# A change to a kernel

A Trainium2 kernel in Tile for eight cores. Each change is traced through the code before it is run; then its result is given, and at the end why.

## The inputs

From the reference program:

~~~python
kernel_name = 'mk_recurrent_d1_jaxref_r4_b4a310'
~~~

The reference program's inputs, by name, type and shape, before any split over the cores:

~~~text
L0_attn_x: bfloat16 [8, 512, 512]
L0_attn_Wq: bfloat16 [512, 512]
L0_attn_Wk: bfloat16 [512, 512]
L0_attn_Wv: bfloat16 [512, 512]
L0_attn_Wo: bfloat16 [512, 512]
L0_ffn_w_fc: bfloat16 [2048, 512]
L0_ffn_w_proj: bfloat16 [512, 2048]
~~~

## The kernel

This version passes the check below.

~~~python
import math
import ml_dtypes
import numpy as np
from concourse import mybir
from concourse.libnrt import PhysicalAddress, get_dma_mask_from_physical, logical_to_physical_core_id
BF = mybir.dt.bfloat16
F32 = mybir.dt.float32
ALU = mybir.AluOpType
ACTF = mybir.ActivationFunctionType
AX = mybir.AxisListType
CORES = ("core_a", "core_b", "hbm")
def input_shard_spec():
    return {
        "L0_attn_x": (CORES, None, None),
        "L0_attn_Wv": (CORES, None),
        "L0_attn_Wo": (CORES, None),
        "L0_ffn_w_fc": (CORES, None),
        "L0_ffn_w_proj": (None, CORES),
    }
def _consts():
    p = np.arange(128)
    t = np.arange(512)
    j = (p % 32) // 2
    inv = np.exp(-math.log(10000.0) * (2.0 * j) / 32.0)
    ang = t[None, :] * inv[:, None]
    rot = np.zeros((128, 128), np.float32)
    for k in range(0, 128, 2):
        rot[k + 1, k] = -1.0
        rot[k, k + 1] = 1.0
    table = np.concatenate([np.cos(ang), np.sin(ang), rot], axis=1)
    return np.eye(128).astype(ml_dtypes.bfloat16), table.astype(ml_dtypes.bfloat16)
def kernel(tc, ins, outs):
    nc = tc.nc
    out = outs[0]
    S = 512
    ET = mybir.EngineType
    x_d = ins["L0_attn_x"][:, :, :].rearrange("b (t p) d -> p (b t) d", p=128)
    w_d = [ins["L0_attn_W" + n][:, :].rearrange("(o p) i -> p o i", p=128) for n in "qk"]
    fc_d = ins["L0_ffn_w_fc"][:, :].rearrange("(o p) i -> p o i", p=128)
    pj_d = ins["L0_ffn_w_proj"][:, :].rearrange("(o p) f -> p o f", p=128)
    id_np, table_np = _consts()
    id_d = nc.inline_tensor(id_np, name="identity")
    cst_d = nc.inline_tensor(table_np, name="rope_table")
    with (
        tc.sbuf_pool(name="big", bufs=1) as big,
        tc.sbuf_pool(name="work", bufs=2) as work,
        tc.sbuf_pool(name="pp", bufs=4) as pp,
        tc.psum_pool(name="ps_s", bufs=2) as ps_s,
        tc.psum_pool(name="ps_mm", bufs=1) as ps_mm,
        tc.psum_pool(name="ps_av", bufs=2) as ps_av,
    ):
        ident = big.tile([128, 128], BF, name="ident")
        x_sb = big.tile([128, 4, S], BF, name="x_sb")
        w_sb = [big.tile([128, 4, 512], BF, name="w_sb%d" % i) for i in range(2)]
        vo_sb = big.tile([128, 512], BF, name="vo_sb")
        allVO = big.tile([128, 8, 4, 128], BF, name="allVO")
        fc_sb = big.tile([128, 2, 512], BF, name="fc_sb")
        pj_sb = big.tile([128, 4, 256], BF, name="pj_sb")
        cst = big.tile([128, 1152], BF, name="cst")
        cos = cst[:, 0:512]
        sin = cst[:, 512:1024]
        rot = cst[:, 1024:1152]
        part_all = big.tile([128, 8, 2], F32, name="part_all")
        allF = big.tile([128, 8, 1024], BF, name="allF")
        allP = big.tile([128, 8, 1028], BF, name="allP")
        ev = [big.tile([128, 8, 512], BF, name="ev%d" % i) for i in range(3)]
        evh = [big.tile([128, 8, 256], BF, name="evh%d" % i) for i in range(2)]
        nc.scalar.preload_act_table_set("gelu_and_others")
        nc.sync.dma_start(out=ident[:], in_=id_d[:, :])
        for tt in range(4):
            nc.sync.dma_start(out=x_sb[:, tt, :], in_=x_d[:, tt, :])
        nc.sync.dma_start(out=w_sb[0][:], in_=w_d[0])
        nc.sync.dma_start(out=fc_sb[:], in_=fc_d)
        nc.sync.dma_start(out=pj_sb[:], in_=pj_d)
        nc.sync.dma_start(out=vo_sb[0:64, :], in_=ins["L0_attn_Wv"][:, :])
        nc.sync.dma_start(out=vo_sb[64:128, :], in_=ins["L0_attn_Wo"][:, :])
        nc.sync.dma_start(out=w_sb[1][:], in_=w_d[1])
        nc.sync.dma_start(out=cst[:], in_=cst_d[:, :])
        for e in evh:
            nc.vector.memset(e[:], 0.0)
        zero = big.tile([128, 128], BF, name="zero")
        nc.gpsimd.memset(zero[:], 0.0)
        mhalf = big.tile([128, 4], F32, name="mhalf")
        nc.gpsimd.memset(mhalf[:], -0.5)
        ones_f = big.tile([128, 128], F32, name="ones_f")
        nc.gpsimd.memset(ones_f[:], 1.0)
        ones_b = big.tile([128, 128], BF, name="ones_b")
        nc.gpsimd.memset(ones_b[:], 1.0)
        v_sb = big.tile([128, 4, 16, 33], BF, name="v_sb")
        nc.gpsimd.memset(v_sb[:, :, :, 32:33], 1.0)
        with (
            tc.collective(
                replica_groups=[list(range(8))],
                shared_outs=[part_all[:], allVO[:], allF[:], allP[:]] + [e[:] for e in ev + evh],
                sems=9,
            ) as cc,
            tc.manual_schedule(engines={ET.PE, ET.Activation, ET.DVE, ET.Pool}),
        ):
            sems = cc.sems
            def gather(k, dst, src):
                inc = cc.remote_dma_broadcast_einops(dst, src, remote_sem=sems[k], repeat="R p f -> S p R f")
                cc.wait_inc(sems[k], inc, acquire=[dst])
            stats = big.tile([128, 4, 6], F32, name="stats")
            mv = big.tile([128, 4, 2], F32, name="mv")
            ve2 = big.tile([128, 4], F32, name="ve2")
            rstd2 = big.tile([128, 4], F32, name="rstd2")
            ve1 = big.tile([128, 4], F32, name="ve1")
            rstd1 = big.tile([128, 4], F32, name="rstd1")
            cfac = big.tile([128, 4], F32, name="cfac")
            xf = big.tile([128, 4, S], BF, name="xf")
            xfT = big.tile([128, 4, S], BF, name="xfT")
            wTq = big.tile([128, 4, 512], BF, name="wTq")
            wTk = big.tile([128, 4, 512], BF, name="wTk")
            def ln_stats(tt):
                nc.vector.bn_stats(stats[:, tt, :], x_sb[:, tt, :])
                nc.vector.bn_aggr(mv[:, tt, :], stats[:, tt, :])
                nc.vector.tensor_scalar(ve2[:, tt : tt + 1], mv[:, tt, 1:2], 1.0 + 1e-6, 1e-11, ALU.mult, ALU.add)
                nc.gpsimd.tensor_tensor(rstd2[:, tt : tt + 1], ve2[:, tt : tt + 1], mhalf[:, tt : tt + 1], ALU.pow)
            nmr = big.tile([128, 4], F32, name="nmr")
            def ln_apply(tt, eng):
                if eng == "a":
                    col = slice(tt, tt + 1)
                    nc.gpsimd.tensor_tensor(nmr[:, col], mv[:, tt, 0:1], rstd2[:, col], ALU.mult)
                    nc.gpsimd.tensor_scalar(nmr[:, col], nmr[:, col], -1.0, None, ALU.mult)
                    nc.scalar.activation(xf[:, tt, :], x_sb[:, tt, :], ACTF.Identity, bias=nmr[:, col], scale=rstd2[:, col])
                    return
                nc.vector.tensor_scalar(xf[:, tt, :], x_sb[:, tt, :], mv[:, tt, 0:1], rstd2[:, tt : tt + 1], ALU.subtract, ALU.mult)
            def xf_transpose(tt):
                pt = ps_av.tile([128, 4, 128], BF, name="av")
                for ic in range(4):
                    nc.tensor.transpose(pt[:, ic, :], xf[:, tt, ic * 128 : (ic + 1) * 128], ident[:])
                return pt
            def w_transpose(src, half):
                pt = ps_mm.tile([128, 4, 256], BF, name="m%d" % half)
                for o in range(2):
                    for ic in range(4):
                        nc.tensor.transpose(pt[:, ic, o * 128 : (o + 1) * 128], src[:, half * 2 + o, ic * 128 : (ic + 1) * 128], ident[:])
                return pt
            def tok(tt):
                return slice(tt * 128, (tt + 1) * 128)
            warm = ps_s.tile([128, 2, 512], F32, name="s")
            for _ in range(36):
                nc.tensor.matmul(warm[:, 0, 0:128], zero[:], zero[:], start=True, stop=True)
            ln_stats(0)
            ln_stats(1)
            ln_apply(0, "a")
            ln_stats(2)
            ln_apply(1, "a")
            ln_stats(3)
            ln_apply(2, "v")
            ln_apply(3, "v")
            nc.gpsimd.tensor_scalar(ve1[:], mv[:, :, 1], 1e-5, None, ALU.add)
            nc.gpsimd.tensor_tensor(rstd1[:], ve1[:], mhalf[:], ALU.pow)
            nc.gpsimd.tensor_tensor(cfac[:], ve2[:], rstd2[:], ALU.mult)
            nc.gpsimd.tensor_tensor(cfac[:], cfac[:], rstd1[:], ALU.mult)
            xp = [xf_transpose(0)]
            nc.vector.tensor_copy(xfT[:, :, tok(0)], xp[0][:])
            wqp = [w_transpose(w_sb[0], 0)]
            nc.scalar.copy(wTq[:, :, 0:256], wqp[0][:])
            for tt in (1, 2, 3):
                xp.append(xf_transpose(tt))
                nc.vector.tensor_copy(xfT[:, :, tok(tt)], xp[tt][:])
            vop = ps_av.tile([128, 4, 128], BF, name="av")
            for ic in range(4):
                nc.tensor.transpose(vop[:, ic, :], vo_sb[:, ic * 128 : (ic + 1) * 128], ident[:])
            mineVO = big.tile([128, 512], BF, name="mineVO")
            nc.scalar.copy(mineVO[:], vop[:].rearrange("p a b -> p (a b)"))
            gather(7, allVO[:].rearrange("p r a b -> p r (a b)"), mineVO[:])
            part = big.tile([128, 2], F32, name="part")
            scr = work.tile([128, 1024], BF, name="scr")
            nc.scalar.activation(scr[:], fc_sb[:].rearrange("p a b -> p (a b)"), ACTF.Abs, accum_out=part[:, 0:1])
            scr = work.tile([128, 1024], BF, name="scr")
            nc.scalar.activation(scr[:], pj_sb[:].rearrange("p a b -> p (a b)"), ACTF.Abs, accum_out=part[:, 1:2])
            qkT = big.tile([128, 2, 4, S], BF, name="qkT")
            def qk(w, c0):
                ps = ps_s.tile([128, 2, 512], F32, name="s")
                wT = (wTq, wTk)[w]
                for k in range(2):
                    c = c0 + k
                    for ic in range(4):
                        nc.tensor.matmul(ps[:, k, :], wT[:, ic, c * 128 : (c + 1) * 128], xfT[:, ic, :], start=ic == 0, stop=ic == 3)
                raw = work.tile([128, 2, 512], BF, name="raw", bufs=3)
                nc.scalar.copy(raw[:], ps[:])
                return raw
            wqp.append(w_transpose(w_sb[0], 1))
            nc.vector.tensor_copy(wTq[:, :, 256:512], wqp[1][:])
            raw_q0 = qk(0, 0)
            pt = ps_av.tile([128, 512], F32, name="av")
            nc.tensor.matmul(pt[:, 0:2], ones_f[:], part[:], start=True, stop=True)
            partm = big.tile([128, 2], F32, name="partm")
            nc.vector.tensor_copy(partm[:], pt[:, 0:2])
            gather(0, part_all[:], partm[:])
            def diagonals(eng, col, n):
                dgs = []
                for k in range(n):
                    dg = work.tile([128, 128], F32, name="dg%d" % k, bufs=1)
                    eng.tensor_scalar(dg[:], ident[:], col[:, k : k + 1], None, ALU.mult)
                    dgs.append(dg)
                return dgs
            def row_broadcast(ps, dgs):
                for k, dg in enumerate(dgs):
                    nc.tensor.matmul(ps[:, k * 128 : (k + 1) * 128], ones_f[:], dg[:], start=True, stop=True)
            dgs = diagonals(nc.vector, cfac, 4)
            rawT = ps_s.tile([128, 2, 1024], BF, name="s")
            for fo in range(2):
                for ic in range(4):
                    nc.tensor.transpose(rawT[:, 0, ic * 256 + fo * 128 : ic * 256 + fo * 128 + 128], fc_sb[:, fo, ic * 128 : (ic + 1) * 128], ident[:])
            for fo in range(2):
                for oc in range(4):
                    nc.tensor.transpose(rawT[:, 1, fo * 512 + oc * 128 : fo * 512 + (oc + 1) * 128], pj_sb[:, oc, fo * 128 : (fo + 1) * 128], ident[:])
            fpT = big.tile([128, 2, 1024], BF, name="fpT")
            nc.scalar.copy(fpT[:, 0, :], rawT[:, 0, :])
            nc.vector.tensor_copy(fpT[:, 1, :], rawT[:, 1, :])
            cb = ps_av.tile([128, 512], F32, name="av")
            row_broadcast(cb, dgs)
            cosc = big.tile([128, 512], BF, name="cosc")
            sinc = big.tile([128, 512], BF, name="sinc")
            nc.vector.tensor_tensor(cosc[:], cb[:], cos, ALU.mult)
            nc.vector.tensor_tensor(sinc[:], cb[:], sin, ALU.mult)
            wkp = [w_transpose(w_sb[1], 0)]
            nc.scalar.copy(wTk[:, :, 0:256], wkp[0][:])
            raw_q1 = qk(0, 2)
            wkp.append(w_transpose(w_sb[1], 1))
            nc.vector.tensor_copy(wTk[:, :, 256:512], wkp[1][:])
            def rope(w, c0, raw):
                qc = work.tile([128, 2, 512], BF, name="qc")
                qs = work.tile([128, 2, 512], BF, name="qs")
                for k in range(2):
                    nc.gpsimd.tensor_tensor(qc[:, k, :], raw[:, k, :], cosc[:], ALU.mult)
                    ps = ps_av.tile([128, 512], F32, name="av")
                    nc.tensor.matmul(ps[:], rot, raw[:, k, :], start=True, stop=True)
                    nc.vector.tensor_tensor(qs[:, k, :], ps[:], sinc[:], ALU.mult)
                nc.vector.tensor_tensor(qkT[:, w, c0 : c0 + 2, :], qc[:], qs[:], ALU.add)
            tot = big.tile([128, 2], F32, name="tot")
            gam = big.tile([128, 2], F32, name="gam")
            thr = big.tile([128, 2], F32, name="thr")
            nthr = big.tile([128, 2], F32, name="nthr")
            mineF = big.tile([128, 1024], BF, name="mineF")
            mineP = big.tile([128, 1028], BF, name="mineP")
            def thresholds():
                nc.vector.tensor_reduce(tot[:], part_all[:].rearrange("p r f -> p f r"), AX.X, ALU.add)
                nc.vector.tensor_scalar(nthr[:], tot[:], -0.5 / 1048576.0, -0.5e-6, ALU.mult, ALU.add)
                nc.vector.tensor_scalar(thr[:], tot[:], 0.5 / 1048576.0, 0.5e-6, ALU.mult, ALU.add)
                nc.vector.tensor_scalar(gam[:], tot[:], 1.0 / 1048576.0, None, ALU.mult)
            def ternary(t, k):
                neg = work.tile([128, 1024], BF, name="scr")
                pos = work.tile([128, 1024], BF, name="scr")
                nc.vector.tensor_scalar(neg[:], fpT[:, k, :], nthr[:, k : k + 1], None, ALU.is_lt)
                nc.vector.tensor_scalar(pos[:], fpT[:, k, :], thr[:, k : k + 1], None, ALU.is_gt)
                nc.vector.tensor_tensor(t, pos[:], neg[:], ALU.subtract)
            def values_of(tt):
                ps = ps_mm.tile([128, 512], F32, name="m%d" % (tt % 2))
                for ic in range(4):
                    nc.tensor.matmul(ps[:], xfT[:, ic, tok(tt)], allVO[:, :, ic, 0:64], start=ic == 0, stop=ic == 3)
                nc.scalar.activation(v_sb[:, tt, :, 0:32], ps[:].rearrange("p (h d) -> p h d", h=16), ACTF.Copy, scale=cfac[:, tt : tt + 1])
            raw_k0 = qk(1, 0)
            thresholds()
            ternary(mineF[:], 0)
            gather(1, allF[:], mineF[:])
            rope(0, 0, raw_q0)
            raw_k1 = qk(1, 2)
            rope(0, 2, raw_q1)
            ternary(mineP[:, 0:1024], 1)
            values_of(0)
            rc = ps_av.tile([128, 4], F32, name="av")
            values_of(1)
            for oc in range(4):
                for fo in range(2):
                    o = fo * 512 + oc * 128
                    nc.tensor.matmul(rc[:, oc : oc + 1], mineP[:, o : o + 128], ones_b[:, 0:1], start=fo == 0, stop=fo == 1)
            nc.vector.tensor_copy(mineP[:, 1024:1028], rc[:])
            gather(2, allP[:], mineP[:])
            rope(1, 0, raw_k0)
            values_of(2)
            values_of(3)
            rope(1, 2, raw_k1)
            hT = big.tile([128, 16, S], BF, name="hT")
            st_ps = ps_av.tile([128, 2, 4], F32, name="av")
            nc.tensor.matmul(st_ps[:].rearrange("p a b -> p (a b)"), zero[:], zero[:, 0:8], start=True, stop=False, skip_group_check=True)
            sums = {}
            def up(r):
                ps = ps_s.tile([128, 2, 512], F32, name="s")
                for fo in range(2):
                    for ic in range(4):
                        o = ic * 256 + fo * 128
                        nc.tensor.matmul(ps[:, fo, :], allF[:, r, o : o + 128], xfT[:, ic, :], start=ic == 0, stop=ic == 3)
                h = hT[:, 2 * r : 2 * r + 2, :]
                nc.scalar.activation(h, ps[:], ACTF.Gelu, scale=gam[:, 0:1])
                h1 = work.tile([128, S], BF, name="h1")
                nc.gpsimd.tensor_tensor(h1[:], hT[:, 2 * r, :], hT[:, 2 * r + 1, :], ALU.add)
                sq = work.tile([128, 2, S], BF, name="sq")
                nc.vector.tensor_tensor(sq[:], h, h, ALU.mult)
                h2 = work.tile([128, S], BF, name="h2")
                nc.vector.tensor_tensor(h2[:], sq[:, 0, :], sq[:, 1, :], ALU.add)
                sums[r] = (h1, h2)
            def hidden_stats(r):
                for k, h in enumerate(sums.pop(r)):
                    for tt in range(4):
                        nc.tensor.matmul(st_ps[:, k, tt : tt + 1], h[:, tok(tt)], ones_b[:, 0:1], start=False, stop=r == 7, skip_group_check=True)
            rs = big.tile([128, 512], F32, name="rs")
            for r in range(8):
                up(r)
                if r >= 2:
                    hidden_stats(r - 2)
                if r == 5:
                    rcs = big.tile([128, 4], F32, name="rcs")
                    nc.vector.tensor_reduce(rcs[:], allP[:, :, 1024:1028].rearrange("p r f -> p f r"), AX.X, ALU.add)
                    dgs = diagonals(nc.vector, rcs, 4)
                if r == 7:
                    rb = ps_mm.tile([128, 512], F32, name="m1")
                    row_broadcast(rb, dgs)
                    nc.vector.tensor_copy(rs[:], rb[:])
            nc.scalar.preload_act_table_set("exp_and_others")
            inv_sqrt = 1.0 / math.sqrt(32.0)
            group = {0: 4, 1: 2, 2: 1, 3: 1}
            units = [(qt, c0, group[qt]) for qt in range(4) for c0 in range(0, 4, group[qt])]
            recs = [big.tile([128, nh, 4, 1], F32, name="rec%d" % u) for u, (_, _, nh) in enumerate(units)]
            pes = {}
            gates = {}
            ctxs = {}
            ctxTs = {}
            pos = {}
            nm = big.tile([128, 4], F32, name="nm")
            hs = big.tile([128, 4], F32, name="hs")
            def scores(u):
                qt, c0, nh = units[u]
                n = qt + 1
                ps = [ps_s.tile([128, 2, 512], F32, name="s") for _ in range(2)]
                for ci in range(nh):
                    for kc in range(n):
                        for j in range(4):
                            o = (ci * n + kc) * 128
                            nc.tensor.matmul(
                                ps[j // 2][:, j % 2, o : o + 128],
                                qkT[j * 32 : j * 32 + 32, 1, c0 + ci, tok(kc)],
                                qkT[j * 32 : j * 32 + 32, 0, c0 + ci, tok(qt)],
                                start=True,
                                stop=True,
                            )
                for half in range(2):
                    pe = pp.tile([128, 2, nh, n, 128], BF, name="pe")
                    nc.scalar.activation(
                        pe[:].rearrange("p b c k q -> p b (c k q)"), ps[half][:, :, 0 : nh * n * 128], ACTF.Exp, scale=inv_sqrt
                    )
                    nc.gpsimd.affine_select(
                        pe[:, :, :, qt, :], pe[:, :, :, qt, :],
                        pattern=[[0, 2], [0, nh], [1, 128]], compare_op=ALU.is_ge, fill=0.0, base=0, channel_multiplier=-1,
                    )
                    pes[u, half] = pe
            def values(u, part):
                qt, c0, nh = units[u]
                n = qt + 1
                nc2 = min(nh, 2)
                av = ps_av.tile([128, nc2, 4, 33], F32, name="av")
                for j in range(4):
                    pe = pes[u, j // 2]
                    for ci in range(nc2):
                        h = (c0 + part * 2 + ci) * 4 + j
                        for kc in range(n):
                            nc.tensor.matmul(av[:, ci, j, :], pe[:, j % 2, part * 2 + ci, kc, :], v_sb[:, kc, h, :], start=kc == 0, stop=kc == n - 1)
                ctx = work.tile([128, nc2, 4, 32], BF, name="ctx")
                rec = recs[u][:, part * 2 : part * 2 + nc2]
                nc.vector.reciprocal(rec, av[:, :, :, 32:33])
                nc.vector.tensor_tensor(ctx[:], av[:, :, :, 0:32], rec.to_broadcast([128, nc2, 4, 32]), ALU.mult)
                ctxs[u, part] = ctx
            def flip(u, part):
                nc2 = min(units[u][2], 2)
                ctx = ctxs.pop((u, part))
                ct = ps_av.tile([128, nc2, 128], BF, name="av")
                for ci in range(nc2):
                    nc.tensor.transpose(ct[:, ci, :], ctx[:, ci].rearrange("p a b -> p (a b)"), ident[:])
                ctxT = work.tile([128, nc2, 128], BF, name="ctxT", bufs=3)
                nc.vector.tensor_copy(ctxT[:], ct[:])
                ctxTs[u, part] = ctxT
            def wo(u, part):
                qt, c0, nh = units[u]
                nc2 = min(nh, 2)
                ctxT = ctxTs.pop((u, part))
                for ci in range(nc2):
                    c = c0 + part * 2 + ci
                    if c == 0:
                        pos[qt] = ps_mm.tile([128, 512], F32, name="m1")
                    po = pos[qt]
                    if qt == 3 and c == 3:
                        for k in range(2):
                            nc.tensor.matmul(po[:, k * 256 : k * 256 + 256], ctxT[:, ci, :], allVO[:, k * 4 : k * 4 + 4, c, 64:128], start=False, stop=True, skip_group_check=True)
                            finish_half(k)
                    else:
                        nc.tensor.matmul(po[:], ctxT[:, ci, :], allVO[:, :, c, 64:128], start=c == 0, stop=c == 3, skip_group_check=True)
                        if c == 3:
                            finish(qt)
            def gate(qt):
                th, hu = gates[qt]
                g = work.tile([128, 512], BF, name="g", bufs=2)
                nc.vector.scalar_tensor_tensor(g[:], th[:], 1.0, hu[:], ALU.add, ALU.mult)
                gates[qt] = g
            def finish(qt):
                sg = work.tile([128, 512], BF, name="sg")
                nc.vector.tensor_tensor(sg[:], pos[qt][:], gates[qt][:], ALU.mult)
                y = work.tile([128, 512], BF, name="y")
                nc.vector.tensor_tensor(y[:], sg[:], x_sb[:, qt, :], ALU.add)
                gather(3 + qt, ev[qt][:], y[:])
                nc.sync.dma_start(out=out[:, tok(qt), :].rearrange("r p d -> p r d"), in_=ev[qt][:])
            def finish_half(k):
                cols = slice(k * 256, k * 256 + 256)
                sg = work.tile([128, 256], BF, name="sgh")
                nc.vector.tensor_tensor(sg[:], pos[3][:, cols], gates[3][:, cols], ALU.mult)
                y = work.tile([128, 256], BF, name="yh")
                nc.vector.tensor_tensor(y[:], sg[:], x_sb[:, 3, cols], ALU.add)
                sem = sems[(6, 8)[k]]
                for arm in tc.SwitchCoreId([ET.Pool], n=512):
                    node, base = arm.pa.node_id, arm.logical - arm.logical % 8
                    to, masks = PhysicalAddress.from_phys(logical_to_physical_core_id(base, node, trn_type="TRN2")), []
                    for r in range(8):
                        masks.append(get_dma_mask_from_physical(logical_to_physical_core_id(base + r, node, trn_type="TRN2"), to.phys))
                    me = arm.logical % 8
                    cc.remote_dma(evh[k][:, me, :], y[:], remote_sem=sem, pid=to.pnc, routing_id=to.rid, dma_engine_mask=masks[me])
                    if me == 0:
                        cc.wait_inc(sem, sum(bin(m).count("1") for m in masks), acquire=[evh[k][:]])
                nc.sync.dma_start(out=out[:, tok(3), cols].rearrange("r p d -> p r d"), in_=evh[k][:])
            def norm_factors():
                hm = big.tile([128, 2, 4], F32, name="hm")
                nc.vector.tensor_scalar(hm[:], st_ps[:], 1.0 / 2048.0, None, ALU.mult)
                nc.vector.tensor_scalar(nm[:], hm[:, 0, :], -1.0, None, ALU.mult)
                hv = big.tile([128, 4], F32, name="hv")
                nc.vector.tensor_tensor(hv[:], hm[:, 0, :], hm[:, 0, :], ALU.mult)
                nc.vector.tensor_tensor(hv[:], hm[:, 1, :], hv[:], ALU.subtract)
                nc.vector.tensor_scalar(hv[:], hv[:], 0.0, 1e-6, ALU.max, ALU.add)
                nc.gpsimd.tensor_tensor(hs[:], hv[:], mhalf[:], ALU.pow)
                nc.vector.tensor_scalar(hs[:], hs[:], gam[:, 1:2], 0.5, ALU.mult, ALU.mult)
            def down(qt):
                ps = ps_mm.tile([128, 512], F32, name="m0")
                for c in range(16):
                    nc.tensor.matmul(ps[:], hT[:, c, tok(qt)], allP[:, c // 2, (c % 2) * 512 : (c % 2) * 512 + 512], start=c == 0, stop=c == 15)
                    if c < 15:
                        yield
                u = work.tile([128, 512], F32, name="u")
                nc.vector.scalar_tensor_tensor(u[:], rs[:], nm[:, qt : qt + 1], ps[:], ALU.mult, ALU.add)
                th = work.tile([128, 512], F32, name="th")
                nc.scalar.activation(th[:], u[:], ACTF.Tanh, scale=hs[:, qt : qt + 1])
                hu = work.tile([128, 512], BF, name="hu")
                nc.vector.tensor_scalar(hu[:], u[:], hs[:, qt : qt + 1], None, ALU.mult)
                gates[qt] = (th, hu)
                yield
            steps = [gen for qt in range(4) for gen in [down(qt)] * 16]
            progress = [0]
            def fill(k):
                for _ in range(min(k, len(steps))):
                    next(steps.pop(0))
                    progress[0] += 1
            gated = [0]
            def gate_ready():
                while gated[0] < 4 and progress[0] >= 16 * (gated[0] + 1) + 2:
                    gate(gated[0])
                    gated[0] += 1
            hidden_stats(6)
            fill(5)
            scores(0)
            hidden_stats(7)
            norm_factors()
            fill(11)
            plan = {0: (2, 3, 2), 1: (2, 3, 0), 2: (2, 3, 0)}
            ready = []
            for u in range(len(units)):
                qt, c0, nh = units[u]
                a, b, c = plan.get(u, (2, 3, 0))
                if u + 1 < len(units):
                    scores(u + 1)
                gate_ready()
                for it in ready:
                    wo(*it)
                ready = []
                fill(a)
                for part in range((nh + 1) // 2):
                    values(u, part)
                    fill(b)
                    flip(u, part)
                    ready.append((u, part))
                fill(c)
            fill(64)
            while gated[0] < 4:
                gate(gated[0])
                gated[0] += 1
            for it in ready:
                wo(*it)
~~~

## The check

Each version is built for the chip and then run in the instruction-level simulator with its race detector on. The run must end, and the outputs must be finite and agree with the reference within bounds. A version can fail by a data race, a semaphore race, a deadlock, NaN or inf, wrong values, a read of memory that it has not written, or a refusal by the build. The simulator fills memory that was never written with NaN and refuses most reads of bytes that still belong to an earlier tile. Tile gives a tile its slot at its first write; tiles of one tag take their slots in the order in which the code first writes them, while other ready work may be reordered; a deadlock over slots is found when the kernel is built.

## Change 1, to the kernel above

~~~diff
--- before.py
+++ after.py
@@ -113,17 +113,12 @@
             wTk = big.tile([128, 4, 512], BF, name="wTk")
             def ln_stats(tt):
                 nc.vector.bn_stats(stats[:, tt, :], x_sb[:, tt, :])
+            def ln_moments(tt):
                 nc.vector.bn_aggr(mv[:, tt, :], stats[:, tt, :])
-                nc.vector.tensor_scalar(ve2[:, tt : tt + 1], mv[:, tt, 1:2], 1.0 + 1e-6, 1e-11, ALU.mult, ALU.add)
-                nc.gpsimd.tensor_tensor(rstd2[:, tt : tt + 1], ve2[:, tt : tt + 1], mhalf[:, tt : tt + 1], ALU.pow)
-            nmr = big.tile([128, 4], F32, name="nmr")
-            def ln_apply(tt, eng):
-                if eng == "a":
-                    col = slice(tt, tt + 1)
-                    nc.gpsimd.tensor_tensor(nmr[:, col], mv[:, tt, 0:1], rstd2[:, col], ALU.mult)
-                    nc.gpsimd.tensor_scalar(nmr[:, col], nmr[:, col], -1.0, None, ALU.mult)
-                    nc.scalar.activation(xf[:, tt, :], x_sb[:, tt, :], ACTF.Identity, bias=nmr[:, col], scale=rstd2[:, col])
-                    return
+            def ln_scale(a, b):
+                nc.vector.tensor_scalar(ve2[:, a:b], mv[:, a:b, 1], 1.0 + 1e-6, 1e-11, ALU.mult, ALU.add)
+                nc.gpsimd.tensor_tensor(rstd2[:, a:b], ve2[:, a:b], mhalf[:, a:b], ALU.pow)
+            def ln_apply(tt):
                 nc.vector.tensor_scalar(xf[:, tt, :], x_sb[:, tt, :], mv[:, tt, 0:1], rstd2[:, tt : tt + 1], ALU.subtract, ALU.mult)
             def xf_transpose(tt):
                 pt = ps_av.tile([128, 4, 128], BF, name="av")
@@ -138,28 +133,47 @@
                 return pt
             def tok(tt):
                 return slice(tt * 128, (tt + 1) * 128)
+            def diagonals(eng, col, n):
+                dgs = []
+                for k in range(n):
+                    dg = work.tile([128, 128], F32, name="dg%d" % k, bufs=1)
+                    eng.tensor_scalar(dg[:], ident[:], col[:, k : k + 1], None, ALU.mult)
+                    dgs.append(dg)
+                return dgs
+            def row_broadcast(ps, dgs):
+                for k, dg in enumerate(dgs):
+                    nc.tensor.matmul(ps[:, k * 128 : (k + 1) * 128], ones_f[:], dg[:], start=True, stop=True)
             warm = ps_s.tile([128, 2, 512], F32, name="s")
-            for _ in range(36):
+            for _ in range(64):
                 nc.tensor.matmul(warm[:, 0, 0:128], zero[:], zero[:], start=True, stop=True)
             ln_stats(0)
             ln_stats(1)
-            ln_apply(0, "a")
+            ln_moments(0)
+            ln_moments(1)
             ln_stats(2)
-            ln_apply(1, "a")
+            ln_scale(0, 2)
             ln_stats(3)
-            ln_apply(2, "v")
-            ln_apply(3, "v")
+            ln_moments(2)
+            ln_moments(3)
+            ln_apply(0)
+            ln_scale(2, 4)
+            ln_apply(1)
+            ln_apply(2)
+            ln_apply(3)
             nc.gpsimd.tensor_scalar(ve1[:], mv[:, :, 1], 1e-5, None, ALU.add)
             nc.gpsimd.tensor_tensor(rstd1[:], ve1[:], mhalf[:], ALU.pow)
             nc.gpsimd.tensor_tensor(cfac[:], ve2[:], rstd2[:], ALU.mult)
             nc.gpsimd.tensor_tensor(cfac[:], cfac[:], rstd1[:], ALU.mult)
-            xp = [xf_transpose(0)]
-            nc.vector.tensor_copy(xfT[:, :, tok(0)], xp[0][:])
             wqp = [w_transpose(w_sb[0], 0)]
             nc.scalar.copy(wTq[:, :, 0:256], wqp[0][:])
-            for tt in (1, 2, 3):
+            xp = []
+            for tt in range(4):
                 xp.append(xf_transpose(tt))
-                nc.vector.tensor_copy(xfT[:, :, tok(tt)], xp[tt][:])
+                if tt % 2:
+                    nc.vector.tensor_copy(xfT[:, :, tok(tt)], xp[tt][:])
+                else:
+                    nc.scalar.copy(xfT[:, :, tok(tt)], xp[tt][:])
+            dgs = diagonals(nc.vector, cfac, 4)
             vop = ps_av.tile([128, 4, 128], BF, name="av")
             for ic in range(4):
                 nc.tensor.transpose(vop[:, ic, :], vo_sb[:, ic * 128 : (ic + 1) * 128], ident[:])
@@ -190,17 +204,6 @@
             partm = big.tile([128, 2], F32, name="partm")
             nc.vector.tensor_copy(partm[:], pt[:, 0:2])
             gather(0, part_all[:], partm[:])
-            def diagonals(eng, col, n):
-                dgs = []
-                for k in range(n):
-                    dg = work.tile([128, 128], F32, name="dg%d" % k, bufs=1)
-                    eng.tensor_scalar(dg[:], ident[:], col[:, k : k + 1], None, ALU.mult)
-                    dgs.append(dg)
-                return dgs
-            def row_broadcast(ps, dgs):
-                for k, dg in enumerate(dgs):
-                    nc.tensor.matmul(ps[:, k * 128 : (k + 1) * 128], ones_f[:], dg[:], start=True, stop=True)
-            dgs = diagonals(nc.vector, cfac, 4)
             rawT = ps_s.tile([128, 2, 1024], BF, name="s")
             for fo in range(2):
                 for ic in range(4):
@@ -222,11 +225,14 @@
             raw_q1 = qk(0, 2)
             wkp.append(w_transpose(w_sb[1], 1))
             nc.vector.tensor_copy(wTk[:, :, 256:512], wkp[1][:])
-            def rope(w, c0, raw):
+            def rope_cos(raw):
                 qc = work.tile([128, 2, 512], BF, name="qc")
+                for k in range(2):
+                    nc.gpsimd.tensor_tensor(qc[:, k, :], raw[:, k, :], cosc[:], ALU.mult)
+                return qc
+            def rope_sin(w, c0, raw, qc):
                 qs = work.tile([128, 2, 512], BF, name="qs")
                 for k in range(2):
-                    nc.gpsimd.tensor_tensor(qc[:, k, :], raw[:, k, :], cosc[:], ALU.mult)
                     ps = ps_av.tile([128, 512], F32, name="av")
                     nc.tensor.matmul(ps[:], rot, raw[:, k, :], start=True, stop=True)
                     nc.vector.tensor_tensor(qs[:, k, :], ps[:], sinc[:], ALU.mult)
@@ -253,30 +259,24 @@
                 for ic in range(4):
                     nc.tensor.matmul(ps[:], xfT[:, ic, tok(tt)], allVO[:, :, ic, 0:64], start=ic == 0, stop=ic == 3)
                 nc.scalar.activation(v_sb[:, tt, :, 0:32], ps[:].rearrange("p (h d) -> p h d", h=16), ACTF.Copy, scale=cfac[:, tt : tt + 1])
+            qc_q0 = rope_cos(raw_q0)
+            thresholds()
             raw_k0 = qk(1, 0)
-            thresholds()
             ternary(mineF[:], 0)
             gather(1, allF[:], mineF[:])
-            rope(0, 0, raw_q0)
+            qc_q1 = rope_cos(raw_q1)
+            rope_sin(0, 0, raw_q0, qc_q0)
             raw_k1 = qk(1, 2)
-            rope(0, 2, raw_q1)
-            ternary(mineP[:, 0:1024], 1)
+            qc_k0 = rope_cos(raw_k0)
+            rope_sin(0, 2, raw_q1, qc_q1)
             values_of(0)
-            rc = ps_av.tile([128, 4], F32, name="av")
             values_of(1)
-            for oc in range(4):
-                for fo in range(2):
-                    o = fo * 512 + oc * 128
-                    nc.tensor.matmul(rc[:, oc : oc + 1], mineP[:, o : o + 128], ones_b[:, 0:1], start=fo == 0, stop=fo == 1)
-            nc.vector.tensor_copy(mineP[:, 1024:1028], rc[:])
-            gather(2, allP[:], mineP[:])
-            rope(1, 0, raw_k0)
+            qc_k1 = rope_cos(raw_k1)
+            rope_sin(1, 0, raw_k0, qc_k0)
             values_of(2)
             values_of(3)
-            rope(1, 2, raw_k1)
+            ternary(mineP[:, 0:1024], 1)
             hT = big.tile([128, 16, S], BF, name="hT")
-            st_ps = ps_av.tile([128, 2, 4], F32, name="av")
-            nc.tensor.matmul(st_ps[:].rearrange("p a b -> p (a b)"), zero[:], zero[:, 0:8], start=True, stop=False, skip_group_check=True)
             sums = {}
             def up(r):
                 ps = ps_s.tile([128, 2, 512], F32, name="s")
@@ -300,9 +300,20 @@
             rs = big.tile([128, 512], F32, name="rs")
             for r in range(8):
                 up(r)
+                if r == 0:
+                    rope_sin(1, 2, raw_k1, qc_k1)
+                    rc = ps_mm.tile([128, 4], F32, name="m0")
+                    for oc in range(4):
+                        for fo in range(2):
+                            o = fo * 512 + oc * 128
+                            nc.tensor.matmul(rc[:, oc : oc + 1], mineP[:, o : o + 128], ones_b[:, 0:1], start=fo == 0, stop=fo == 1)
+                    nc.vector.tensor_copy(mineP[:, 1024:1028], rc[:])
+                    gather(2, allP[:], mineP[:])
+                    st_ps = ps_av.tile([128, 2, 4], F32, name="av")
+                    nc.tensor.matmul(st_ps[:].rearrange("p a b -> p (a b)"), zero[:], zero[:, 0:8], start=True, stop=False, skip_group_check=True)
                 if r >= 2:
                     hidden_stats(r - 2)
-                if r == 5:
+                if r == 6:
                     rcs = big.tile([128, 4], F32, name="rcs")
                     nc.vector.tensor_reduce(rcs[:], allP[:, :, 1024:1028].rearrange("p r f -> p f r"), AX.X, ALU.add)
                     dgs = diagonals(nc.vector, rcs, 4)
@@ -401,30 +412,35 @@
                 nc.vector.tensor_tensor(y[:], sg[:], x_sb[:, qt, :], ALU.add)
                 gather(3 + qt, ev[qt][:], y[:])
                 nc.sync.dma_start(out=out[:, tok(qt), :].rearrange("r p d -> p r d"), in_=ev[qt][:])
+            yh = {}
             def finish_half(k):
                 cols = slice(k * 256, k * 256 + 256)
                 sg = work.tile([128, 256], BF, name="sgh")
                 nc.vector.tensor_tensor(sg[:], pos[3][:, cols], gates[3][:, cols], ALU.mult)
-                y = work.tile([128, 256], BF, name="yh")
-                nc.vector.tensor_tensor(y[:], sg[:], x_sb[:, 3, cols], ALU.add)
-                sem = sems[(6, 8)[k]]
+                yh[k] = work.tile([128, 256], BF, name="yh")
+                nc.vector.tensor_tensor(yh[k][:], sg[:], x_sb[:, 3, cols], ALU.add)
+            def send_last():
+                pair = (sems[6], sems[8])
                 for arm in tc.SwitchCoreId([ET.Pool], n=512):
                     node, base = arm.pa.node_id, arm.logical - arm.logical % 8
-                    to, masks = PhysicalAddress.from_phys(logical_to_physical_core_id(base, node, trn_type="TRN2")), []
-                    for r in range(8):
-                        masks.append(get_dma_mask_from_physical(logical_to_physical_core_id(base + r, node, trn_type="TRN2"), to.phys))
-                    me = arm.logical % 8
-                    cc.remote_dma(evh[k][:, me, :], y[:], remote_sem=sem, pid=to.pnc, routing_id=to.rid, dma_engine_mask=masks[me])
+                    cores = [logical_to_physical_core_id(base + r, node, trn_type="TRN2") for r in range(8)]
+                    masks = [get_dma_mask_from_physical(c, cores[0]) for c in cores]
+                    to, me = PhysicalAddress.from_phys(cores[0]), arm.logical % 8
+                    for k in range(2):
+                        cc.remote_dma(evh[k][:, me, :], yh[k][:], remote_sem=pair[k], pid=to.pnc, routing_id=to.rid, dma_engine_mask=masks[me])
                     if me == 0:
-                        cc.wait_inc(sem, sum(bin(m).count("1") for m in masks), acquire=[evh[k][:]])
-                nc.sync.dma_start(out=out[:, tok(3), cols].rearrange("r p d -> p r d"), in_=evh[k][:])
-            def norm_factors():
-                hm = big.tile([128, 2, 4], F32, name="hm")
-                nc.vector.tensor_scalar(hm[:], st_ps[:], 1.0 / 2048.0, None, ALU.mult)
-                nc.vector.tensor_scalar(nm[:], hm[:, 0, :], -1.0, None, ALU.mult)
+                        for k in range(2):
+                            cc.wait_inc(pair[k], sum(bin(m).count("1") for m in masks), acquire=[evh[k][:]])
+                for k in range(2):
+                    nc.sync.dma_start(out=out[:, tok(3), k * 256 : k * 256 + 256].rearrange("r p d -> p r d"), in_=evh[k][:])
+            def norm_mean():
+                nc.vector.tensor_scalar(nm[:], st_ps[:, 0, :], -1.0 / 2048.0, None, ALU.mult)
+            def norm_scale():
                 hv = big.tile([128, 4], F32, name="hv")
-                nc.vector.tensor_tensor(hv[:], hm[:, 0, :], hm[:, 0, :], ALU.mult)
-                nc.vector.tensor_tensor(hv[:], hm[:, 1, :], hv[:], ALU.subtract)
+                hq = big.tile([128, 4], F32, name="hq")
+                nc.vector.tensor_scalar(hv[:], st_ps[:, 1, :], 1.0 / 2048.0, None, ALU.mult)
+                nc.vector.tensor_tensor(hq[:], nm[:], nm[:], ALU.mult)
+                nc.vector.tensor_tensor(hv[:], hv[:], hq[:], ALU.subtract)
                 nc.vector.tensor_scalar(hv[:], hv[:], 0.0, 1e-6, ALU.max, ALU.add)
                 nc.gpsimd.tensor_tensor(hs[:], hv[:], mhalf[:], ALU.pow)
                 nc.vector.tensor_scalar(hs[:], hs[:], gam[:, 1:2], 0.5, ALU.mult, ALU.mult)
@@ -450,36 +466,39 @@
                     progress[0] += 1
             gated = [0]
             def gate_ready():
-                while gated[0] < 4 and progress[0] >= 16 * (gated[0] + 1) + 2:
+                while gated[0] < 4 and (progress[0] >= 16 * (gated[0] + 1) + 2 or not steps):
                     gate(gated[0])
                     gated[0] += 1
             hidden_stats(6)
             fill(5)
             scores(0)
             hidden_stats(7)
-            norm_factors()
+            norm_mean()
             fill(11)
-            plan = {0: (2, 3, 2), 1: (2, 3, 0), 2: (2, 3, 0)}
+            norm_scale()
+            last = len(units) - 1
             ready = []
-            for u in range(len(units)):
-                qt, c0, nh = units[u]
-                a, b, c = plan.get(u, (2, 3, 0))
-                if u + 1 < len(units):
-                    scores(u + 1)
-                gate_ready()
+            def flip_ready():
+                for it in ready:
+                    flip(*it)
+            def wo_ready():
                 for it in ready:
                     wo(*it)
-                ready = []
-                fill(a)
+                ready.clear()
+            for u, (qt, c0, nh) in enumerate(units):
+                if u < last:
+                    scores(u + 1)
+                flip_ready()
+                gate_ready()
+                fill(2)
                 for part in range((nh + 1) // 2):
                     values(u, part)
-                    fill(b)
-                    flip(u, part)
+                    if part == 0:
+                        wo_ready()
+                    fill(2 + (u < 6))
+                for part in range((nh + 1) // 2):
                     ready.append((u, part))
-                fill(c)
-            fill(64)
-            while gated[0] < 4:
-                gate(gated[0])
-                gated[0] += 1
-            for it in ready:
-                wo(*it)
+            flip_ready()
+            gate_ready()
+            wo_ready()
+            send_last()
~~~

### Trace

1. The diff in order.
- LN: `ln_stats` is split into `ln_stats`, `ln_moments` and `ln_scale(a, b)`. `nmr` and the ACT path of `ln_apply` go.
- `diagonals` and `row_broadcast` move up, and `warm` grows from 36 to 64 matmuls.
- The W transpose goes ahead of the `xf` transposes. The `xfT` copies alternate ACT and DVE. The first `dgs` is built earlier (tags `dg0`..`dg3`).
- `rope` becomes `rope_cos` (Pool, tag `qc`) and `rope_sin` (tags `qs`, `av`).
- The order of thresholds, ropes, values and the second ternary changes.
- `rc` moves to tag `m0`. `rc`, `gather(2)` and `st_ps` move inside `r == 0`, after `up(0)`. `rcs` moves from r = 5 to r = 6.
- `finish_half` stops sending. `send_last` sends both halves on sems 6 and 8.
- `norm_factors` becomes `norm_mean` (writes `nm`) and `norm_scale` (writes `hs`), with `fill(11)` between them.
- The unit loop delays flips, calls `wo_ready` after part 0 and uses new fill counts.

2. LN. DVE writes stats 0 and 1, mv 0 and 1, stats 2, then ve2[0:2]. Pool writes rstd2[0:2]. `ln_apply(0)` follows mv 2 and 3 and reads mv 0 and rstd2 column 0, both already issued. `ln_apply(2)` follows `ln_scale(2, 4)`. `mv[:, a:b, 1]` and `ve2[:, a:b]` are both [128, 2]. `cfac` needs `ve2` and `rstd2` in full, and both `ln_scale` calls precede it. Every operand is in SBUF, so Pool can reach it here.

3. Transposes. `wqp` takes `m0` (4*256*2 = 2048 bytes, one bank). `av` has two slots: xp 0 and 1 take them, and xp 2 gets one of them at the latest after the ACT copy of tile 0. That copy stands earlier in ACT's order and depends only on PE's transpose 0, so no cycle forms. `dgs` on DVE waits for Pool's `cfac`, which waits only on earlier DVE and Pool work.

4. Does the `dg` tag with bufs=1 collide? The first set is read by `row_broadcast(cb, dgs)`. The second is written at r = 6, far later, and read at r = 7. The reads of the first set precede the second set's writes in program order.

5. Rope slots. `qc` has two: q0 and q1 fill them. k0 needs q0 released, whose last reader is the add in `rope_sin(0, 0, raw_q0, qc_q0)`, before `qc_k0` in the text. k1 needs q1 released by `rope_sin(0, 2, ...)`, also earlier. `raw` has three: raw_k1 needs raw_q0 free, and `rope_sin(0, 0, ...)` precedes `qk(1, 2)`. No cycle over slots.

6. Loop trip r = 0. `up(0)` needs `allF`, from `gather(1)`. `rope_sin(1, 2, ...)` uses two `av` tiles, then `st_ps` takes one. `rc` takes `m0` after `values_of(2)`, whose reader is ACT. `ternary(mineP[:, 0:1024], 1)` stands before the loop and the copy of `rc` into `mineP[:, 1024:1028]` before `gather(2)`, so `mineP` is complete when `gather(2)` reads it. `hidden_stats(0)` first runs at r = 2, after the zero matmul with `start=True`. At r = 6 `rcs` reads `allP` after the gather's wait. The second write of qkT for k completes before `scores(0)` is traced.

7. The norm split: who writes `hs` before its first read? `hs = big.tile([128, 4], F32, name="hs")` has writes only in `norm_scale`: the Pool `pow` into `hs[:]` and the `tensor_scalar` after it. Readers outside `norm_scale` are in `down`: `scale=hs[:, qt : qt + 1]` on ACT and `hu` on DVE.

8. Counting the generator. `down(0)` has `if c < 15: yield`, so `next` number 1 runs c = 0, number 8 runs c = 7, number 15 runs c = 14. Number 16 runs c = 15, does not yield there, and goes on through `u`, `th`, `hu` to the last `yield`. `steps` holds `down(0)` sixteen times first.

9. The calls are `fill(5)`, `scores(0)`, `hidden_stats(7)`, `norm_mean()`, `fill(11)`, `norm_scale()`. 5 + 11 = 16, so the sixteenth `next` happens inside `fill(11)`. `u` reads `rs`, written at r = 7, and `nm`, written by `norm_mean`: fine. Then `nc.scalar.activation(th[:], u[:], ACTF.Tanh, scale=hs[:, qt : qt + 1])` with qt = 0 is emitted while nothing has written `hs`.

10. Could Tile order that read after the later write? Dependencies are tracked in trace order, so a later write is a write after read: `norm_scale` would wait for the reads, not the reverse. ACT, DVE and Pool are moreover under `manual_schedule`, and DVE's `hu` stands ahead of the `norm_scale` instructions on the same engine. In the old text `norm_factors()` stood before `fill(11)` and closed this; that line is gone. Could `down` have been changed? The hunk headers put it between two hunks at the same offset of 16, so it is unaltered. The read for qt = 0 therefore touches bytes of `hs` that were never written, on every schedule. `hs` has no slot before that read either, its first write coming later.

11. Unit loop. Eleven units. Progress at the start of u = 1 is 16 + 2 + 6 = 24, so gate 0 passes (needs 18). u = 3 starts at 34, gate 1 (34). u = 7 starts at 53, gate 2 (50). u = 10 reaches 64 and `not steps` lets gate 3 through. All steps are consumed. `flip` precedes `wo` for each pair. For u = 0 the two `ctx` tiles fit the two slots, and the flips come before u = 1's values.

12. `send_last`. `yh` has two slots for k = 0 and 1, both written in the final `wo_ready`. Sems 6 and 8 each get one wait, and the mask sum is as before. The output DMAs follow the waits that acquire `evh`. The names resolve at call time.

13. Ranking. Only step 9 fails, and it is certain, since no branch or schedule intervenes. It is met as a read of never-written memory before any NaN could travel through Tanh to an output. The forecast is a failure by reading `hs` before its first write, caught at the build or as the simulator reaches that ACTIVATE.

Verdict before the run: it reads memory that it has not written, or goes out of bounds (chance of passing: 3 in 100).

### Result

The version read memory that it had not written, or went out of bounds.

~~~text
concourse.bass_interp.WorkerFailure: Worker process crashed during simulation: 7 (exit code 1), 8 (exit code 1)
Worker 7 raised RuntimeError: Attempt to read data for sbuf tensor hs_732 (id: 117) accessed memory that's uninitialized
(The other workers' errors are in this exception's `raised`, and on stderr.)
~~~

## Trying a fix

Step 9 found this fault: the message's tensor `hs_732` is `hs`, read uninitialized by the sixteenth `next` inside `fill(11)`. The repair must put `norm_scale()` before that `next`; placing it after the fifteenth keeps the split and most of the overlap.

~~~diff
--- before.py
+++ after.py
@@ -475,6 +475,7 @@
             hidden_stats(7)
             norm_mean()
-            fill(11)
+            fill(10)
             norm_scale()
+            fill(1)
             last = len(units) - 1
             ready = []
~~~

After `fill(5)` and `fill(10)` the generator has run c = 0 to 14 and touched no `hs`; `norm_scale()` then writes all four columns, and `fill(1)` emits the Tanh and `hu`. Progress is still 16, so the later gate counts stand. No new tile appears, and `st_ps` keeps its `av` slot until its last read as before. The remaining risk is a fault in the unit loop or `send_last` that the crash hid. Chance of passing: 88 in 100.

The patched version passed the check.

The run confirms that the patch cures the fault and that the crash hid no second one that this check finds; the patched version was not run on a chip. `norm_scale()` still stands after fifteen of the sixteen steps, so the change's split stays. It gives up only the last step of the overlap, in trace order. Calling it directly before `fill(11)` would also put the writes first, but would leave no fill between the two norm parts.

## Why change 1 failed

The rule comes from the code and from the checker's refusal of unwritten bytes: the bytes of an on-chip tile that an instruction such as this Tanh or `hu` reads must be written by an instruction traced before it or, in a gather's buffer, by the peers' writes that a wait traced before it acquires. No peer writes `hs`, so only this core's own instructions could fill it. A later write cannot feed an earlier read; Tile can only hold that write back behind the read. Before change 1, `norm_factors()` stood ahead of `fill(11)` and protected both readers.

A chip would be harmed: Tanh and `hu` of token tile 0 would use whatever bytes lay there, so its gate would be wrong (not run).

The trace in hindsight. The forecast was right. Steps 8 and 9 decided it. The recounts of step 11 hold: eleven units, gates at 24, 34, 53 and 64, and the patched version keeps them, since 5 + 10 + 1 is still 16. Step 10's "`hs` has no slot before that read either" was not needed, and the message does not settle it. Step 13's "caught at the build or" left the place open; the message shows that the build went through and the simulation stopped. Its "that ACTIVATE" is one of two possible readers, the Tanh and `hu`, since the message names neither.

To carry over. When a setup call is moved past a call that advances a generator, count the `next` calls, including the one that runs past the last conditional `yield`. Check that every tile read there has its writer traced earlier.
